# A change to a kernel

A Trainium2 kernel in Tile for eight cores. Each change is traced through the code before it is run; then its result is given, and at the end why.

## The inputs

From the reference program:

~~~python
kernel_name = 'mk_seq_preln_d1_jaxref_r4_e4cb5b'
~~~

The reference program's inputs, by name, type and shape, before any split over the cores:

~~~text
L0_attn_x: bfloat16 [8, 1024, 256]
L0_attn_ln1_g: bfloat16 [256]
L0_attn_ln1_b: bfloat16 [256]
L0_attn_ln2_g: bfloat16 [256]
L0_attn_ln2_b: bfloat16 [256]
L0_attn_Wr: bfloat16 [256, 256]
L0_attn_Ww: bfloat16 [256, 256]
L0_attn_Wk: bfloat16 [256, 256]
L0_attn_Wv: bfloat16 [256, 256]
L0_attn_Wo: bfloat16 [256, 256]
L0_attn_time_decay: bfloat16 [256]
L0_attn_time_first: bfloat16 [256]
L0_attn_Wkey: bfloat16 [1024, 256]
L0_attn_Wval: bfloat16 [256, 1024]
L0_attn_Wrec: bfloat16 [256, 256]
L0_ffn_expert_sel: bfloat16 [32, 256]
L0_ffn_keys: bfloat16 [32, 256, 128]
L0_ffn_values: bfloat16 [32, 128, 256]
~~~

## The kernel

This version passes the check below.

~~~python
import math
from contextlib import ExitStack
import concourse.bass as bass
import concourse.tile as tile
from concourse import mybir
from concourse.masks import make_identity
AF = mybir.ActivationFunctionType
ALU = mybir.AluOpType
BF = mybir.dt.bfloat16
F32 = mybir.dt.float32
S, D, F, NE, P = 1024, 256, 1024, 32, 128
EPS = 1e-5
LN_SCALE = 2.0 ** -37
TMAX = 256
TILES = [1, 2, 2, 2, 1]
STARTS = [0, 1, 3, 5, 7]
NCH = len(TILES)
LEAD = 2
ORDER = (
)
def input_shard_spec():
    return {"L0_attn_x": (("core_a", "core_b", "hbm"), None, None)}
def kernel(tc, ins, outs):
    nc = tc.nc
    out = outs[0]
    x = ins["L0_attn_x"]
    PSUM = bass.MemoryType.PSUM
    with ExitStack() as es:
        def pool(name, bufs, **kw):
            return es.enter_context(tc.tile_pool(name=name, bufs=bufs, **kw))
        const = pool("const", 1)
        work = pool("work", 1)
        small = pool("small", 6)
        scp = pool("scp", 4)
        krp = pool("krp", 2)
        gbp = pool("gbp", 8)
        dram = pool("dram", 1, space=bass.MemoryType.DRAM)
        psAs = [pool(f"psA{i}", 2, space=PSUM) for i in range(2)]
        psS = pool("psS", 3, space=PSUM)
        psO = pool("psO", 1, space=PSUM)
        nc.scalar.preload_act_table_set("natural_log_exp_and_others")
        ident = const.tile([P, P], BF, name="ident")
        make_identity(nc, ident[:])
        xt = [const.tile([P, TILES[c], D], BF, name=f"x{c}") for c in range(NCH)]
        def loadx(eng, c):
            eng.dma_start(out=xt[c][:], in_=x[0, STARTS[c] * P:(STARTS[c] + TILES[c]) * P, :].rearrange("(n p) d -> p n d", p=P))
        NV = 5
        colb = const.tile([P, NV, 2], BF, name="colb")
        colf = const.tile([P, NV, 2], F32, name="colf")
        def loadcol(eng, i, key):
            eng.dma_start(out=colb[:, i, :], in_=ins[key][:].rearrange("(h p) -> p h", p=P))
        def cvt(i, n):
            return nc.gpsimd.tensor_copy(colf[:, i:i + n, :], colb[:, i:i + n, :])
        g1, b1, tdec, g2, b2 = (colf[:, i, :] for i in range(NV))
        def loadT(name, key, rows, cols):
            t = const.tile([P, cols // P, rows], BF, name=name)
            nc.sync.dma_start_transpose(out=t[:], in_=ins[key][:, :])
            return t
        loadx(nc.scalar, 0)
        for i, key in enumerate(("ln1_g", "ln1_b", "time_decay", "ln2_g", "ln2_b")):
            loadcol(nc.scalar if i < 3 else nc.sync, i, f"L0_attn_{key}")
        WwT = loadT("WwT", "L0_attn_Ww", D, D)
        WkT = loadT("WkT", "L0_attn_Wk", D, D)
        WvT = loadT("WvT", "L0_attn_Wv", D, D)
        loadx(nc.sync, 1)
        WrT = loadT("WrT", "L0_attn_Wr", D, D)
        WoT = loadT("WoT", "L0_attn_Wo", D, D)
        WkeyT = loadT("WkeyT", "L0_attn_Wkey", F, D)
        WrecT = loadT("WrecT", "L0_attn_Wrec", D, D)
        loadx(nc.sync, 2)
        WvalT = loadT("WvalT", "L0_attn_Wval", D, F)
        selT = loadT("selT", "L0_ffn_expert_sel", NE, D)
        loadx(nc.sync, 3)
        loadx(nc.sync, 4)
        keys = const.tile([P, 2, NE, P], BF, name="keys")
        vals = const.tile([P, NE, D], BF, name="vals")
        for q in range(4):
            e0 = q * 8
            for h in range(2):
                nc.sync.dma_start(out=keys[:, h, e0:e0 + 8, :],
                                  in_=ins["L0_ffn_keys"][e0:e0 + 8, h * P:(h + 1) * P, :].rearrange("e p f -> p e f"))
            nc.sync.dma_start(out=vals[:, e0:e0 + 8, :],
                              in_=ins["L0_ffn_values"][e0:e0 + 8].rearrange("e f v -> f e v"))
        def cst(name, v):
            t = const.tile([P, 1], F32, name=name)
            nc.vector.memset(t[:], v)
            return t
        c_eps = cst("c_eps", EPS)
        c_eps2 = cst("c_eps2", EPS * EPS)
        c_den = cst("c_den", 1e-8 * LN_SCALE)
        c_lns = cst("c_lns", math.log(LN_SCALE))
        dbc = const.tile([P, 2, TMAX], F32, name="dbc")
        decay = const.tile([P, 2], F32, name="decay")
        nc.gpsimd.memset(dbc[:], 1.0)
        def stats(src, tag, out):
            n = src.shape[1]
            mv = small.tile([P, n, 2], F32, name=f"mv{tag}")
            out.append(mv)
            sts = [small.tile([P, 6], F32, name=f"st{tag}{i}") for i in range(n)]
            for i in range(n):
                yield nc.vector.bn_stats(sts[i][:], src[:, i, :])
            for i in range(n):
                yield nc.vector.bn_aggr(mv[:, i, :], sts[i][:])
        def rstd(mv, bias, scale, tag, out):
            r = small.tile([P, mv.shape[1]], F32, name=f"r{tag}")
            out.append(r)
            yield nc.scalar.activation(r[:], mv[:, :, 1], AF.Ln, bias=bias[:], scale=scale)
            yield nc.scalar.activation(r[:], r[:], AF.Exp, scale=-0.5)
        def normalize(dst, src, mv, r):
            for i in range(src.shape[1]):
                yield nc.vector.tensor_scalar(dst[:, i, :], src[:, i, :], mv[:, i, 0:1], r[:, i:i + 1],
                                              op0=ALU.subtract, op1=ALU.mult)
        def transpose_to(psA, dst, src, g=None, b=None):
            n = src.shape[1]
            ps = psA.tile([P, 2, n * P], BF, name="pa")
            for h in range(2):
                for i in range(n):
                    t = nc.tensor.transpose(ps[:, h, i * P:(i + 1) * P], src[:, i, h * P:(h + 1) * P], ident[:])
                yield t
            if g is None:
                yield nc.scalar.copy(dst[:], ps[:])
            else:
                for h in range(2):
                    yield nc.scalar.activation(dst[:, h, :], ps[:, h, :], AF.Identity, bias=b[:, h:h + 1],
                                               scale=g[:, h:h + 1])
        last = {}
        out1s, gbs, yTs = {}, {}, {}
        def attn(c):
            NT = TILES[c]
            T = NT * P
            psA = psAs[c % 2]
            z = str(c % 2)
            xc = xt[c]
            res = []
            def wt(name, dt, shape=(P, 2, T)):
                return work.tile(list(shape), dt, name=name + z)
            yield from stats(xc, "1", res)
            mv = res[-1]
            yield from rstd(mv, c_eps2, 1.0 + EPS, "r1", res)
            r1 = res[-1]
            xn = wt("xn", BF, (P, NT, D))
            yield from normalize(xn, xc, mv, r1)
            xnT = wt("xnT", BF)
            if c == 0:
                yield cvt(0, 3)
            yield from transpose_to(psA, xnT, xn, g1, b1)
            if c == 0:
                yield nc.scalar.activation(decay[:], tdec, AF.Exp)
                for h in range(2):
                    yield nc.gpsimd.tensor_scalar(dbc[:, h, :], dbc[:, h, :], decay[:, h:h + 1], None, op0=ALU.mult)
                yield cvt(3, 2)
            def proj(W):
                ps = psA.tile([P, 2, T], F32, name="pa")
                for h in range(2):
                    for k in range(2):
                        t = nc.tensor.matmul(ps[:, h, :], lhsT=W[:, k, h * P:(h + 1) * P], rhs=xnT[:, k, :],
                                             start=(k == 0), stop=(k == 1))
                return ps, t
            ew = wt("ew", F32)
            psw, t = proj(WwT)
            yield t
            yield nc.scalar.activation(ew[:], psw[:], AF.Exp)
            psk, t = proj(WkT)
            yield t
            yield nc.vector.tensor_tensor(ew[:], psk[:], ew[:], op=ALU.subtract)
            yield nc.scalar.activation(ew[:], ew[:], AF.Exp)
            ek = ew
            den = wt("den", F32)
            num = wt("num", F32)
            last[c] = [(den[:, h, T - 1:T], num[:, h, T - 1:T]) for h in range(2)]
            for h in range(2):
                yield nc.vector.tensor_tensor_scan(den[:, h, :], dbc[:, h, :T], ek[:, h, :], last[c - 1][h][0] if c else 0.0,
                                                   op0=ALU.mult, op1=ALU.add)
            psv, t = proj(WvT)
            yield t
            ev = wt("ev", F32)
            yield nc.vector.tensor_tensor(ev[:], psv[:], ek[:], op=ALU.mult)
            psr, t = proj(WrT)
            yield t
            er = wt("er", F32)
            yield nc.scalar.activation(er[:], psr[:], AF.Exp, scale=-1.0)
            yield nc.gpsimd.tensor_scalar(er[:], er[:], 2.0 ** 60, 1.0, op0=ALU.min, op1=ALU.add)
            yield nc.scalar.activation(er[:], er[:], AF.Ln)
            ld = wt("ld", F32)
            yield nc.scalar.activation(ld[:], den[:], AF.Ln, bias=c_den[:], scale=LN_SCALE)
            for h in range(2):
                yield nc.vector.tensor_tensor_scan(num[:, h, :], dbc[:, h, :T], ev[:, h, :], last[c - 1][h][1] if c else 0.0,
                                                   op0=ALU.mult, op1=ALU.add)
            yield nc.vector.tensor_tensor(ld[:], ld[:], er[:], op=ALU.add)
            yield nc.scalar.activation(ld[:], ld[:], AF.Exp, scale=-1.0, bias=c_lns[:])
            rw = wt("rw", BF)
            yield nc.vector.tensor_tensor(rw[:], ld[:], num[:], op=ALU.mult)
            yield from rstd(mv, c_eps, 1.0, "r0", res)
            r0 = res[-1]
            nm = small.tile([P, NT], F32, name="nm")
            yield nc.vector.scalar_tensor_tensor(nm[:], mv[:, :, 0], -1.0, r0[:], op0=ALU.mult, op1=ALU.mult)
            hh = wt("hh", F32, (P, NT, D))
            for i in range(NT):
                yield nc.gpsimd.tensor_scalar(hh[:, i, :], xc[:, i, :], r0[:, i:i + 1], nm[:, i:i + 1],
                                              op0=ALU.mult, op1=ALU.add)
            ps = psA.tile([P, NT, D], F32, name="pa")
            for i in range(NT):
                for k in range(2):
                    t = nc.tensor.matmul(ps[:, i, :], lhsT=rw[:, k, i * P:(i + 1) * P], rhs=WoT[:, k, :],
                                         start=(k == 0), stop=(k == 1))
            yield t
            yield nc.vector.tensor_tensor(hh[:], ps[:], hh[:], op=ALU.add)
            x2 = hh
            yield from stats(x2, "2", res)
            mv2 = res[-1]
            yield from rstd(mv2, c_eps, 1.0, "r2", res)
            r2 = res[-1]
            xn2 = wt("xn", BF, (P, NT, D))
            yield from normalize(xn2, x2, mv2, r2)
            out1 = const.tile([P, NT, D], F32, name=f"out1_{c}")
            yield nc.gpsimd.tensor_tensor(out1[:], x2[:], xc[:], op=ALU.add)
            x2T = wt("x2T", BF)
            yield from transpose_to(psA, x2T, xn2, g2, b2)
            kk = work.tile([P, 8, T], BF, name="kk" + z)
            FG = 512 // T
            for f in range(0, 8, FG):
                ps = psA.tile([P, FG, T], F32, name="pa")
                for j in range(FG):
                    for k in range(2):
                        t = nc.tensor.matmul(ps[:, j, :], lhsT=WkeyT[:, k, (f + j) * P:(f + j + 1) * P], rhs=x2T[:, k, :],
                                             start=(k == 0), stop=(k == 1))
                yield t
                kr = krp.tile([P, FG, T], BF, name="kr" + z)
                yield nc.scalar.activation(kr[:], ps[:], AF.Relu)
                yield nc.vector.tensor_tensor(kk[:, f:f + FG, :], kr[:], kr[:], op=ALU.mult)
            ps = psA.tile([P, NT, D], F32, name="pa")
            for i in range(NT):
                for k in range(2):
                    t = nc.tensor.matmul(ps[:, i, :], lhsT=x2T[:, k, i * P:(i + 1) * P], rhs=WrecT[:, k, :],
                                         start=(k == 0), stop=(k == 1))
            yield t
            rr = wt("rr", F32, (P, NT, D))
            yield nc.scalar.activation(rr[:], ps[:], AF.Exp, scale=-1.0)
            yield nc.gpsimd.tensor_scalar(rr[:], rr[:], 2.0 ** 60, 1.0, op0=ALU.min, op1=ALU.add)
            yield nc.scalar.activation(rr[:], rr[:], AF.Ln)
            yield nc.scalar.activation(rr[:], rr[:], AF.Exp, scale=-1.0)
            pv = psA.tile([P, NT, D], F32, name="pa")
            for i in range(NT):
                for k in range(8):
                    t = nc.tensor.matmul(pv[:, i, :], lhsT=kk[:, k, i * P:(i + 1) * P], rhs=WvalT[:, k, :],
                                         start=(k == 0), stop=(k == 7))
                yield t
            yield nc.vector.tensor_tensor(rr[:], pv[:], rr[:], op=ALU.mult)
            yield nc.vector.tensor_tensor(out1[:], rr[:], out1[:], op=ALU.add)
            yield from stats(out1, "3", res)
            mv3 = res[-1]
            yield from rstd(mv3, c_eps, 1.0, "r3", res)
            r3 = res[-1]
            y = wt("xn", BF, (P, NT, D))
            yield from normalize(y, out1, mv3, r3)
            yT = const.tile([P, 2, T], BF, name=f"yT{c}")
            yield from transpose_to(psA, yT, y)
            pl = psA.tile([P, NT, NE], F32, name="pa")
            for i in range(NT):
                for k in range(2):
                    t = nc.tensor.matmul(pl[:, i, :], lhsT=yT[:, k, i * P:(i + 1) * P], rhs=selT[:, k, :],
                                         start=(k == 0), stop=(k == 1))
            yield t
            L = small.tile([P, NT, NE], F32, name="L")
            sg = small.tile([P, NT, NE], F32, name="sg")
            yield nc.scalar.activation(sg[:], pl[:], AF.Exp, scale=-1.0)
            yield nc.vector.tensor_copy(L[:], pl[:])
            m8 = small.tile([P, NT, 8], F32, name="m8")
            gt = small.tile([P, NT, NE], BF, name="gt")
            gb = []
            yield nc.vector.tensor_scalar(sg[:], sg[:], 1.0, None, op0=ALU.add)
            yield nc.vector.reciprocal(sg[:], sg[:])
            for i in range(NT):
                yield nc.vector.max(m8[:, i, :], L[:, i, :])
            for i in range(NT):
                yield nc.vector.scalar_tensor_tensor(gt[:, i, :], L[:, i, :], m8[:, i, 3:4], sg[:, i, :],
                                                     op0=ALU.is_ge, op1=ALU.mult)
            out1s[c], gbs[c], yTs[c] = out1, gb, yT
            if c == 0:
                g = const.tile([P, NE, T], BF, name="gb0")
                for q in range(0, NE, 4):
                    pg = psA.tile([P, 4, T], F32, name="pa")
                    for j in range(4):
                        t = nc.tensor.matmul(pg[:, j, :], lhsT=gt[:, 0, q + j:q + j + 1].to_broadcast([P, P]),
                                             rhs=ident[:], start=True, stop=True)
                    yield t
                    gb.append(g[:, q:q + 4, :])
                    yield nc.scalar.copy(g[:, q:q + 4, :], pg[:])
            else:
                pg = psA.tile([NE, T], BF, name="pa")
                for i in range(NT):
                    t = nc.tensor.transpose(pg[:, i * P:(i + 1) * P], gt[:, i, :], ident[:])
                yield t
                gT = small.tile([NE, T], BF, name="gT")
                yield nc.vector.tensor_copy(gT[:], pg[:])
                gd = dram.tile([NE, T], BF, name=f"gd{c}")
                yield nc.sync.dma_start(out=gd[:], in_=gT[:])
                for q in range(4):
                    g = gbp.tile([P, 8, T], BF, name="gb")
                    for j in range(0, 8, 512 // T):
                        gb.append(g[:, j:j + 512 // T, :])
                    yield nc.sync.dma_start(out=g[:], in_=gd[q * 8:(q + 1) * 8, :].partition_broadcast(P))
        def moe(c):
            n = TILES[c]
            W = n * P
            G = 512 // W
            yT, gb, out1 = yTs[c], gbs[c], out1s[c]
            acc = psO.tile([P, n, D], F32, name="acc")
            pend = []
            def keymm(e0):
                ps = psS.tile([P, G, W], F32, name="ps")
                for j in range(G):
                    for k in range(2):
                        t = nc.tensor.matmul(ps[:, j, :], lhsT=keys[:, k, e0 + j, :], rhs=yT[:, k, :],
                                             start=(k == 0), stop=(k == 1))
                yield t
                gsl = gb[e0 // G]
                sc = scp.tile([P, G, W], BF, name="sc")
                if c > 0 and (e0 // G) % 3 != 0:
                    sr = scp.tile([P, G, W], BF, name="sr")
                    yield nc.scalar.activation(sr[:], ps[:], AF.Relu)
                    yield nc.vector.tensor_tensor(sc[:], sr[:], gsl, op=ALU.mult)
                else:
                    yield nc.vector.scalar_tensor_tensor(sc[:], ps[:], 0.0, gsl, op0=ALU.max, op1=ALU.mult)
                pend.append((e0, sc))
            def accmm(e0, sc):
                for j in range(G):
                    e = e0 + j
                    for i in range(n):
                        t = nc.tensor.matmul(acc[:, i, :], lhsT=sc[:, j, i * P:(i + 1) * P], rhs=vals[:, e, :],
                                             start=(e == 0 and i == 0), stop=(e == NE - 1), skip_group_check=True)
                return t
            for e0 in range(0, NE, G):
                yield from keymm(e0)
                if len(pend) > LEAD:
                    yield accmm(*pend.pop(0))
            while pend:
                yield accmm(*pend.pop(0))
            o = const.tile([P, n, D], BF, name=f"o{c}")
            yield nc.vector.tensor_tensor(o[:], acc[:], out1[:], op=ALU.add)
            every = const.tile([P, 8, n, D], BF, name=f"every{n}")
            with tc.collective(replica_groups=[list(range(8))], shared_outs=[every[:]], sems=1) as cc:
                (recv,) = cc.sems
                inc = cc.remote_dma_broadcast_einops(every[:], o[:], remote_sem=recv, repeat="R p n d -> S p R n d")
                cc.wait_inc(recv, inc, acquire=[every[:]])
            r0 = STARTS[c] * P
            for r in range(8):
                eng = nc.scalar if c == NCH - 1 and r % 2 else nc.sync
                t = eng.dma_start(out=out[r, r0:r0 + W, :].rearrange("(n p) d -> p n d", p=P), in_=every[:, r, :, :])
            yield t
        streams = {}
        def step(z):
            if z not in streams:
                streams[z] = moe("abcde".index(z)) if z in "abcde" else attn(int(z))
            return next(streams[z], None)
        E = mybir.EngineType
        import sys
        seq = '0a1b2c3d4e'
        for z in seq:
            n = 0
            while True:
                t = step(z)
                if t is None:
                    break
                print("OPMAP", z, n, t.ins.name, flush=True)
                n += 1
~~~

## The check

Each version is built for the chip and then run in the instruction-level simulator with its race detector on. The run must end, and the outputs must be finite and agree with the reference within bounds. A version can fail by a data race, a semaphore race, a deadlock, NaN or inf, wrong values, a read of memory that it has not written, or a refusal by the build. The simulator fills memory that was never written with NaN and refuses most reads of bytes that still belong to an earlier tile. Tile gives a tile its slot at its first write; tiles of one tag take their slots in the order in which the code first writes them, while other ready work may be reordered; a deadlock over slots is found when the kernel is built.

## Change 1, to the kernel above

~~~diff
--- before.py
+++ after.py
@@ -17,6 +17,14 @@
 NCH = len(TILES)
 LEAD = 2
 ORDER = (
+    "0000000000110001100000100000000111111110000110000000010001111111100000000002200022000211111000000101"
+    "2110101000011000000010000000000001100000a222211aaaa1212aaa111111222a122aa12221222211111111111112aaa2"
+    "2122111121111122221111111111112111222111222222aaa1aaaaaaa1a2222222222221222222222213333433242221bbbb"
+    "33332243bbbbbb3bbbbbbbab3bbb3bbb4222b222222232222222222223bbbbbbb23bbbb2bbbbbbbbbbb3333332bbb3bbbbbb"
+    "3bb2333b2c44444ccccc444b4c433444444433333ccccccc433cccc3333433ccccccc33333333ccc33444333333333334444"
+    "c43ccccccc4443cccc433334ccc33443333444444443344333333333333333444443cccc444434443cccc44ccc44444444cc"
+    "ccc344444433ddddddddddddddddddddddddcdddddddddddddddd4dddddd4ddddddddddd4dd4deeeeeeeeeeeeeeeeeeeeeee"
+    "eeeeeeee"
 )
 def input_shard_spec():
     return {"L0_attn_x": (("core_a", "core_b", "hbm"), None, None)}
@@ -354,13 +362,8 @@
                 streams[z] = moe("abcde".index(z)) if z in "abcde" else attn(int(z))
             return next(streams[z], None)
         E = mybir.EngineType
-        import sys
-        seq = '0a1b2c3d4e'
-        for z in seq:
-            n = 0
-            while True:
-                t = step(z)
-                if t is None:
-                    break
-                print("OPMAP", z, n, t.ins.name, flush=True)
-                n += 1
+        with tc.manual_schedule(engines={E.PE, E.Activation, E.DVE, E.Pool}):
+            for z in ORDER:
+                step(z)
+        for z in "01234abcde":
+            assert step(z) is None
~~~

### Trace

1. The diff by hunk.
   - Hunk 1 fills `ORDER`, empty before, with seven strings of 100 characters and one of 8. It touches no buffer itself.
   - Hunk 2 replaces the sequential loop over `'0a1b2c3d4e'` with `with tc.manual_schedule(engines={E.PE, E.Activation, E.DVE, E.Pool})` over `ORDER`, then `assert step(z) is None`. It drops the prints. Shapes, pools, tags and operands stay. What changes is emission order, hence how the first writes to the shared tags interleave, among them `pa`, the `work` tags with suffix `z`, `kr`, `gb`, `ps`, `sc`, `sr`, `acc`, `every1`, `every2`.

2. Do the step counts close the asserts? An attn stream yields 54 fixed steps plus 13·NT, plus key steps (6 for T=128, 12 for T=256), plus a tail.
   - Stream 0: 54+13+6+5 (two `cvt`, decay, two dbc)+16 = 94.
   - Streams 1 to 3: 54+26+12+7 = 99 each. Stream 4: 54+13+6+7 = 80.
   - Moe a: 8 groups × 2, + 8 accmm, + 2 = 26. Moe b, c, d: 6×2+10×3+16+2 = 60 each. Moe e: 3×2+5×3+8+2 = 31.
   - The total is 708, and `ORDER` holds 708 characters. Per symbol, 0 has 64+30 = 94, 1 has 31+35+33 = 99, a has 14+11+1 = 26, and 4 ends 70+6+4 = 80. The d's are 24+16+6+11+2+1 = 60, and the e's are 23+8 = 31.
   
   Each generator stands at its last yield, so the assert call emits nothing and returns None.

3. Are the Python tables filled before use? `last[c - 1]` is read at the den scans (step 18 of stream 1) and num scans (27).
   - In string 1 the running counts are 0:10, 1:2, 0:13, 1:4, 0:18, 1:5, 0:26, 1:13, 0:30, 1:15, 0:38, 1:16, 0:41, 1:24, 0:51, 2:2, 0:54, 2:4, 0:57, 2:5, 1:29.
   - Stream 1 reaches 18 with stream 0 at 41, past its den scans (20, 21). It reaches 27 at 0:57, past the num scans (29, 30).
   - Stream 2 reaches 18 with 1 at 52, and 27 with 1 at 66. Stream 3 reaches 18 with 2 at 96, and 27 with 2 at 98. Stream 4 reaches 15 and 24 with 3 at 30 and 53 or later. Every carry column is written before it is read.
   - `colf` 0 to 2 is written at 0:6 and `dbc` at 0:12 and 13. Stream 1 first reads g1 at its step 11 (0 at 26) and `dbc` at 18. `cvt(3, 2)` at 0:14 comes ahead of every g2 read.

4. Does a moe start before its gates? The first a follows 0:94. Streams 1, 2 and 3 reach 99 just before the first b, c and d: "…2221bbbb", then "2c" with 2:99, then "33ddd". For e, stream 4 hits 80 one d before the e's. So `yTs`, `gbs` and `out1s` exist, and `gb[e0 // G]` is in range.

5. Do streams of one parity collide on the one-slot `work` tags or the two `pa` banks? A fixed engine order could deadlock if a later tile's first write were emitted before the old tile's last read.
   - Streams 0 and 2: the early 2's reach only step 6, touching stats and rstd in `small`. Its `xn0` write (step 7) is in "a2222", after 0:94. The first `pa` write, step 9, is later still.
   - Streams 1 and 3: 3 stops at 6 with 1 at 98. Step 7 opens string 4, after 1:99.
   - Streams 2 and 4: 4 is at 4 when 2 is at 97. Step 5 comes in "44444", after 2:99.
   - den and num: 3's `den1` write (18) follows 2's carry reads at 18 and 19. Stream 4's `den0` write at 15 follows 3's at 18 and 19, since 3 is at 30. The num carries close likewise: 2:28 is emitted before 3:27, and 3:28 before 4:24.
   
   `small` has 6 slots and at most five tiles a tag. Those collisions do not arise.

6. Is `acc` (one bank in psO) rewritten too early? The first accmm is step 9 for b, c and d, after groups of 2, 3 and 3 steps. The reader, `o[:]`, is a:25, b:59, c:59, d:59.
   - b begins with a at 25. c begins after b:59 ("333b2c").
   - d begins with c at 59, and e begins after d:60. Each old bank has its read emitted first.
   
   The `start=(e == 0 and i == 0)` clear covers a whole bank, as the Trainium skill's PSUM page says. It therefore matters that no other open group shares that bank; `pa`, `ps` and `acc` fill 4+3+1 = 8 separate banks.

7. `ps`, `sc`, `sr`: the moes' key and accumulate parts never interleave by step 6. Inside one, pend holds at most three `sc` when accmm pops, and `scp` has four. No slot shortage.

8. `gb` has 8 slots, four tiles per stream from 1 on. Streams 1 and 2 fill all eight. Stream 3's writes (96 to 99) need b's reads done, and b is at 60 back in string 5. Stream 4's 77 to 80 need c's reads; they come after c:60, between d's. Those DMAs run from SP, which is not in the manual set, but the slots are released by instructions already emitted.

9. Could the collective hang Pool? b:60, c:60 and d:60 share `every2`; a:26 and e:31 share `every1`. The previous moe's output DMAs are emitted in its own last step, before the next `shared_outs`. Every core emits the same order, and each collective needs `o`, its peers and earlier output DMAs, none of which is emitted later. The body of `tc.collective` is not printed, including which engine waits. On the printed lines no edge points forward, so a Pool wait costs time only.

10. Is any new instruction or operand added? None. `E` is bound just above the `with`. The body of `manual_schedule` is not printed; it is read as fixing emission order on four engines. Cross-engine data still needs semaphores, which come from tracked accesses rather than queue order.

11. Weighing: every data dependence and slot reuse traced points backward in `ORDER`, so an acyclic schedule exists, and arithmetic is unchanged. The riskiest access is b's first accmm into `acc` close behind a; it is closed because a's 25th step, `o[:]` from `acc`, stands in string 3 before the first b. What remains is the unseen behaviour of `manual_schedule` around collectives. The forecast is a pass.

Verdict before the run: it passes the check (chance of passing: 88 in 100).

### Result

The version passed the check.

## Why change 1 passed

A near version deadlocked:

~~~text
concourse.bass_interp.DeadlockException: Deadlock detected!
Tile acc_1962 (needed by I-2000, InstMatmult from kernel.py::338) is waiting for a slot of tag 'acc' (without tag= or offset=, a tile's tag is its name) of pool 'psO' (bufs=1); all of that tag's slots are held by acc_1777.
Tile sc_1983 (needed by I-1986, InstTensorTensor from kernel.py::330) is waiting for a slot of tag 'sc' (without tag= or offset=, a tile's tag is its name) of pool 'scp' (bufs=4); all of that tag's slots are held by sc_1934, sc_1947, sc_1960, sc_1972.
If the tiles on a line above must be live at the same time, raise bufs= for their tag or give some of them another tag.
[cut]
~~~

From that version to this one:

~~~diff
--- before.py
+++ after.py
@@ -18,12 +18,12 @@
 LEAD = 2
 ORDER = (
-    "0000000000000000011111100000000011111110000011100000100100011111100100000111001123111101223211000000"
-    "0221010011110011111111110011111111000000001111100000000000000003130000411140a2222aaaaaaaaa2a21211331"
-    "221121111111111112111111222222222212122aaaaaa12222aaa222aaaa244212221b33333333332222222223a333223332"
-    "22222222222a33332333bbb3bbbbbb3333bbbbbbbb3333222223333bbbbbb3b333333bbbbbbbbb333b2b3332333333333322"
-    "222bbb22222222b3bbb333b3bb3b333bbbb333bbb3333333bbbbb333b22233222223333232222c4444444444444444444444"
-    "444444444444cccccccccccccccccccccccccccc444444cccccccccccccc44cccc3cccccccccccc3c4444444444444444444"
-    "44444444443344444dddddddddddddddddddddddddddddddddddddddddddddddddddddddeeeeeeeeeeeeeeeeeeeeeeeeeeee"
-    "eeeddddd"
+    "0000000000110001100000100000000111111110000110000000010001111111100000000002200022000211111000000101"
+    "2110101000011000000010000000000001100000a222211aaaa1212aaa111111222a122aa12221222211111111111112aaa2"
+    "2122111121111122221111111111112111222111222222aaa1aaaaaaa1a2222222222221222222222213333433242221bbbb"
+    "33332243bbbbbb3bbbbbbbab3bbb3bbb4222b222222232222222222223bbbbbbb23bbbb2bbbbbbbbbbb3333332bbb3bbbbbb"
+    "3bb2333b2c44444ccccc444b4c433444444433333ccccccc433cccc3333433ccccccc33333333ccc33444333333333334444"
+    "c43ccccccc4443cccc433334ccc33443333444444443344333333333333333444443cccc444434443cccc44ccc44444444cc"
+    "ccc344444433ddddddddddddddddddddddddcdddddddddddddddd4dddddd4ddddddddddd4dd4deeeeeeeeeeeeeeeeeeeeeee"
+    "eeeeeeee"
 )
 def input_shard_spec():
~~~

The easiest place to break is a handoff between moes. `psO` has one slot for `acc`, and PE and DVE run in the order that `ORDER` emits.

A moe of two-tile c ends with its drained accmms at steps 57 and 58, and `o[:]` reading `acc` at 59. In this version `ORDER` has a at 25, b at 59, c at 59 and d at 60 when the next moe opens. Every old `acc` is therefore read, and every old `sc` consumed, before the new one's first write.

The near version puts e's 31 steps ahead of d's last five ("eeeddddd"), with d at 55. Three of d's `sc` still await accmm steps 56 to 58, and `acc` awaits its read at 59. Likely, by the order of ids:
- `acc_1777` is d's and `acc_1962` is e's.
- `sc_1934`, `sc_1947` and `sc_1960` are d's pending three, and `sc_1972` is e's first.
- e's second group cannot get `sc_1983`.
- I-2000 is e's first accmm, step 9. It stands on PE before d's accmms, which alone lead to freeing the slots.

The rule, from the message and the pool code: a fixed order is safe for a slot when it emits the slot's last use, read or write, before the next tile's first write. It deadlocks, as here, when that write stands on an engine ahead of work that the last reader needs.

On a chip. No chip run of this version is shown, and a pass in the simulator leaves that open.

The trace in hindsight. The forecast was right. Step 6 decided it, with step 7 following from it: the near version breaks exactly that handoff. The recounts hold, among them 708 characters, b's first accmm at step 9, stream 2 at 18 with stream 1 at 52, and d's 60.

Steps 9 and 10 rested on unprinted bodies: `tc.collective` and `manual_schedule`. The doubt in step 9 about who waits is partly settled by the tools' source: `cc.wait_inc(recv, inc, acquire=[every[:]])` itself holds no engine, and later accesses to `every` on this core wait. The near version's deadlock supports step 10's reading that the manual order binds the listed engines. Step 5 did not look at `krp`; the pass closes it.

To carry over. When a change fixes emission order by hand, count each stream's position at every handoff of a shared tag. Check that the old tile's last read is emitted before the first write that needs its slot, starting with pools of one slot.
